# A change to a kernel

A Trainium2 kernel in raw Bass for eight cores. Each change is traced through the code before it is run; then its result is given, and at the end why.

## The inputs

From the reference program:

~~~python
kernel_name = 'mk_sandwich_d1_jaxref_1024_8fa582'
~~~

The reference program's inputs, by name, type and shape, before any split over the cores:

~~~text
L0_attn_x: float32 [8, 4096, 1024]
L0_ffn_slot_init: float32 [64, 1024]
L0_ffn_w1: float32 [2048, 512]
L0_ffn_b1: float32 [512]
L0_ffn_w2: float32 [512, 64]
L0_ffn_b2: float32 [64]
L0_ffn_tau: float32 [1]
L0_ffn_Wih: float32 [3072, 1024]
L0_ffn_Whh: float32 [3072, 1024]
L0_ffn_bih: float32 [3072]
L0_ffn_bhh: float32 [3072]
L0_ffn_wq: float32 [1024, 256]
L0_ffn_bq: float32 [256]
L0_ffn_wk: float32 [1024, 256]
L0_ffn_bk: float32 [256]
L0_ffn_wv: float32 [1024, 1024]
L0_ffn_bv: float32 [1024]
L0_ffn_ln_g: float32 [1024]
L0_ffn_ln_b: float32 [1024]
L0_ffn_wvp: float32 [1024, 1024]
L0_ffn_bvp: float32 [1024]
L0_ffn_wo: float32 [1024, 1024]
L0_ffn_bo: float32 [1024]
~~~

## The kernel

This version passes the check below. Parts that the changes do not touch are left out, as marked.

~~~python
import numpy as np
import ml_dtypes
import concourse.bass as bass
import concourse.mybir as mybir
from concourse.bass_utils import run_bass_kernel_spmd
from contextlib import ExitStack
F32 = mybir.dt.float32
BF16 = mybir.dt.bfloat16
AF = mybir.ActivationFunctionType
OP = mybir.AluOpType
AX = mybir.AxisListType.X
P = 128
NT = 32
NP = NT // 2
D = 1024
H = 512
NS = 64
DQ = 256
EPS = 1e-5
ROOT_EPS = EPS ** 0.5
NCORES = 8
NX1 = 5
GROUPS = (0, 1, 2, 3, 4, 6, 8, 10, 12, 16, 20, 24, 28, NT)
NX3 = 8
GC = 4
NW = 3
NSP = 4
NMID = 3
NCHUNK = 52
NG = NCHUNK // GC
ROWS = ("bhr", "bhz", "bhn", "bir", "biz", "bin", "bv", "g", "b", "bo")
NROW = 2 * len(ROWS)
SELECT = {"r": ("bhr", "bir"), "z": ("bhz", "biz"), "hn": ("bhn",), "in": ("bin",), "bv": ("bv",),
          "g": ("g",), "b": ("b",), "bo0": 0, "bo1": 1}
NSEL = len(SELECT)
def _build():
    nc = bass.Bass("TRN2", target_bir_lowering=False, dynamic_dma_scratch_size=4096)
    def din(name, shp, dt=F32):
        return nc.dram_tensor(name, shp, dt, kind="ExternalInput").ap()
    x_d = din("x", [NP, P, 2 * D])
    out_d = nc.dram_tensor("out", [NT * P, D], F32, kind="ExternalOutput").ap()
    w1a_d = din("w1a", [2, P, 2 * D])
    w1b_d = din("w1b", [2, P, 2 * D])
    w2_d = din("w2", [P, 4 * NS])
    b1_d = din("b1", [P, 4])
    b2_d = din("b2", [NS])
    tau_d = din("tau", [1])
    st_d = din("slotT", [P, 8 * NS])
    spk_d = din("slotP", [P, H])
    whh_d = din("whh", [3, 2, 2, P, 2 * D])
    wmid_d = din("wmid", [NG, 2, P, 2 * D])
    x2_d = nc.dram_tensor("x2", [NSP, P, 2 * D], F32, kind="Internal").ap()
    rows_d = din("rows", [NROW, H])
    bqk_d = din("bqk", [P, 12])
    cmat_d = din("c_mat", [P, 4 * P], BF16)
    ce2_d = din("c_e2", [P, NT])
    cps_d = din("c_ps", [P, P])
    csel_d = din("c_sel", [NS, NSEL * P], BF16)
    out_r = out_d.rearrange("(j p) c -> p j c", p=P)
    def row(ap, n, parts):
        return ap.rearrange("(o j) -> o j", o=1).broadcast_to((parts, n))
    es = ExitStack()
    with es:
        sbt = lambda name, shp, dt=F32: es.enter_context(nc.sbuf_tensor(name, shp, dt))
        sem = lambda name: es.enter_context(nc.semaphore(name))
        sb_x = sbt("sb_x", [P, NT * D])
        cmat = sbt("cmat", [P, 4 * P], BF16)
        c_e2 = sbt("ce2", [P, NT])
        alpha = sbt("alpha", [P, NT * NS], BF16)
        gh = sbt("gh", [P, 3 * H])
        sT = sbt("sT", [P, 8 * NS], BF16)
        w2 = sbt("w2_s", [P, 4 * NS], BF16)
        b2b = sbt("b2b", [P, NS])
        mv = sbt("mv", [P, NT * 2])
        nm = sbt("nm", [P, NT])
        r1 = sbt("r1", [P, NT])
        sq = sbt("sqs", [P, NT])
        s2 = sq
        vr = sbt("vr", [P, NT])
        r3 = vr
        half = sbt("half", [P, 4])
        nb = sbt("nb", [P, NT])
        tmp = sbt("tmp", [P, 8])
        smT = sbt("smT", [P, 8], BF16)
        smf = sbt("smf", [P, 8])
        b1c = sbt("b1c", [P, 4])
        hbias = sbt("hbias", [P, 4])
        brow = sbt("brow", [NS, H], BF16)
        csel = sbt("csel", [NS, NSEL * P], BF16)
        tau = sbt("tau_s", [P, 1])
        itau = sbt("itau", [P, 1])
        dnr = mv[:, 0:1]
        bn6 = sbt("bn6", [P, 24])
        bqk = sbt("bqk_s", [P, 12])
        wsl = sbt("wsl", [P, NW * GC * D], BF16)
        x1b = sbt("x1b", [P, NX1 * D], BF16)
        tri, upr, one, eye = (cmat[:, k * P:(k + 1) * P] for k in range(4))
        R0 = es.enter_context(nc.psum_tensor("R0", [P, D], F32))
        R1 = es.enter_context(nc.psum_tensor("R1", [P, D], F32))
        R2 = es.enter_context(nc.psum_tensor("R2", [P, D], F32))
        R3 = es.enter_context(nc.psum_tensor("R3", [P, D], F32))
        RR = [R0, R1, R2, R3]
        SI = R2[:, 0:H]
        XB = R2[:, H:D].bitcast(BF16)
        BA = R3[:, 0:H]
        BB = R3[:, H:D]
        SPARE = R0[:, H:D]
        DN = R1[:, 0:1]
        ea = ExitStack()
        sba = lambda name, shp, dt=F32: ea.enter_context(nc.sbuf_tensor(name, shp, dt))
        w1a = sba("w1a_s", [P, 8 * H], BF16)
        junk = sba("junk", [P, 2 * D], BF16)
        xT = sba("xT", [P, 2 * 8 * 2 * P], BF16)
# ... lines 114 to 117 left out
        m8 = sba("m8", [P, 16])
        zb = sba("zb", [P, 4])
        rz = sba("rz", [P, 4])
        ea.close()
        w1b = x3b[:, 4 * D:4 * D + 8 * H]
        rowf = alpha[0:NS, 16 * NS:32 * NS].bitcast(F32)
        rowh = alpha[32:64, 8 * NS:16 * NS]
# ... lines 125 to 127 left out
        sbm = lambda name, shp, dt=F32: em.enter_context(nc.sbuf_tensor(name, shp, dt))
# ... lines 129 to 150 left out
        def xs(j):
            return sb_x[:, j * D:(j + 1) * D]
        def x1s(j):
            return x1b[:, (j % NX1) * D:(j % NX1 + 1) * D]
        def x3s(j):
            return x3b[:, (j % NX3) * D:(j % NX3 + 1) * D]
        def pair(p):
            return sb_x[:, 2 * p * D:2 * (p + 1) * D]
        def slot(g):
            if NW <= g < NW + NSP:
                return pair(g - NW).bitcast(BF16)
            ten, k = ((wsl, g) if g < NW else (x1b, 0) if g == 7 else (msl, g - 8) if g < 11 else (wsl, g - 11))
            return ten[:, k * GC * D:(k + 1) * GC * D]
        def wch(c):
            return slot(c // GC)[:, (c % GC) * D:(c % GC + 1) * D]
        xTv = xT[:].rearrange("p (u c t k) -> p u c t k", u=2, t=2, k=P)
        s_xin = {a: sem(f"xin{a}") for a in (0, 1, *range(2, NT, 2))}
        s_wm = [sem(f"wm{g}") for g in range(NG)]
        s_whh = [[sem(f"whh{g}{u}") for u in range(2)] for g in range(3)]
        s_spill = [sem(f"spill{p}") for p in range(NSP)]
        s_back = [sem(f"back{p}") for p in range(NSP)]
        s_rows = [sem(f"rows{k}") for k in range(2)]
        (s_st, s_w1a, s_w1b, s_w2, s_cmat, s_e2, s_tau, s_b1, s_b2, s_sel, s_bqk, s_spk, s_ps, s_out) = (
            sem(f"d_{n}") for n in ("st", "w1a", "w1b", "w2", "cmat", "e2", "tau", "b1", "b2", "sel", "bqk",
                                    "spk", "ps", "out"))
        s_set, s_r1, s_s2, s_r3, s_x3 = (sem(n) for n in ("set", "r1", "s2", "r3", "x3"))
        s_x1 = [sem("x1even"), sem("x1odd")]
        s_bn, s_agg, s_var, s_nb, s_x2, s_xT = (sem(n) for n in ("bn", "agg", "var", "nb", "x2", "xT"))
        s_log, s_top, s_low, s_dist, s_wgt, s_al = (sem(n) for n in ("log", "top", "low", "dist", "wgt", "al"))
        s_smT, s_bhi, s_brow, s_itau, s_hbias = (sem(n) for n in ("smT", "bhi", "brow", "itau", "hbias"))
        s_cum, s_tr, s_hA, s_hB, s_lg, s_si, s_gate, s_c0 = (
            sem(n) for n in ("cum", "tr", "hA", "hB", "lg", "si", "gate", "c0"))
        s_sqc, s_sqx, s_gA, s_gB, s_exp, s_gh = (
            sem(n) for n in ("sqc", "sqx", "gA", "gB", "exp", "gh"))
        (s_dn, s_siT0, s_pr, s_pz, s_pn, s_alT, s_snT0, s_qk, s_sc, s_pv, s_ebT0, s_sco, s_gb, s_psm, s_yT0, s_pvp, s_po) = (sem("m_" + n) for n in ("dn", "siT0", "pr", "pz", "pn", "alT", "snT0", "qk", "sc", "pv", "ebT0", "sco",
                                          "gb", "psm", "yT0", "pvp", "po"))
        (s_siT, s_ebd0, s_gates, s_snT, s_qk1, s_soft, s_norm, s_yT, s_svT, s_mean, s_svd0) = (
            sem("m_" + n) for n in ("siT", "ebd0", "gates", "snT", "qk1", "soft", "norm", "yT", "svT", "mean", "svd0"))
        (s_tr_r, s_tr_z, s_tr_n, s_aT, s_eb, s_vb, s_msq, s_svf, s_svd1, s_yrs) = (
            sem("m_" + n) for n in ("tanh_r", "tanh_z", "tanh_n", "aT", "eb", "vb", "msq", "svf", "svd1",
                                    "yrs"))
        s_tp, s_tq, s_tv, s_ts, s_tf = (sem("t_" + n) for n in ("prod", "sqr", "var", "scale", "sum"))
        def group(j):
            return max(k for k, a in enumerate(GROUPS) if a <= j)
        def xin(j):
            return s_xin[j if j < 2 else j - j % 2]
        NQ = NT // 4
        LOAD_AT = {2: (2,), 4: (0, 1, 3), 5: (4, 5, 6), 7: (7,)}
        GATE_AT = {4: 0, 6: 1, 8: 2}
        turns = list(range(2 * NSP, NT)) + list(range(2 * NSP))
        def a_bank(i):
            return {NP - 3: R0[:, 0:H], NP - 2: R0[:, H:D], NP - 1: R1[:, H:D]}.get(i, BA)
        def b_bank(i):
            return R1[:, 0:H] if i == NP - 2 else BB
        def LG(i):
            return R0[:, 0:2 * NS] if i == NP - 1 else BA[:, 0:2 * NS]
        def by4(ap):
            return ap.rearrange("p (t s) -> p t s", s=NS)
        def sp_program(s):
            def load_x(a, n):
                o = a % 2 * D
                s.dma_start(out=sb_x[:, a * D:(a + n) * D], in_=x_d[a // 2, :, o:o + n * D]).then_inc(s_xin[a], 16)
# ... lines 213 to 216 left out
            load_x(6, 2)
            s.wait_ge(s_w1a, 16)
            for a in range(8, 24, 2):
                load_x(a, 2)
            def spill(p):
                s.wait_ge(s_x2, 2 * p + 2)
                s.dma_start(out=x2_d[p], in_=pair(p)).then_inc(s_spill[p], 16)
# ... lines 224 to 227 left out
            for p in range(NSP):
                spill(p)
            s.dma_start(out=bqk[:], in_=bqk_d).then_inc(s_bqk, 16)
            s.wait_ge(s_cum, NT)
            s.dma_start(out=spk, in_=spk_d).then_inc(s_spk, 16)
            s.wait_ge(s_al, NP // 2)
            s.wait_ge(s_si, NT)
            s.wait_ge(s_sqx, NT)
            s.dma_start(out=c_ps[:], in_=cps_d).then_inc(s_ps, 16)
            for p in range(NSP):
                s.wait_ge(s_spill[p], 16)
# ... lines 239 to 246 left out
            for u, j in enumerate(turns):
                s.wait_ge(s_tf, u + 1)
                s.dma_start(out=out_r[:, j, :], in_=xs(j)).then_inc(s_out, 16)
            s.wait_ge(s_out, 16 * NT)
        def pool_program(g):
            def load(name_sem, out, in_):
                g.dma_start(out=out, in_=in_).then_inc(name_sem, 16)
            def load_group(name_sem, out, in_):
                load(name_sem, out.rearrange("p (k c) -> p k c", c=2 * D), in_.rearrange("k p c -> p k c"))
            def load_whh(n):
                for u in range(2):
                    load_group(s_whh[n][u], whh_at[n][:, u * GC * D:(u + 1) * GC * D], whh_d[n, u])
            def stats_pow(k):
                a, b = GROUPS[k], GROUPS[k + 1]
                g.wait_ge(s_var, k + 1)
                g.tensor_tensor(r1[:, a:b], r1[:, a:b], half[:, 0:b - a], op=OP.pow).then_inc(s_r1, 1)
            def make_x1(j):
                if not 0 <= j < NT:
                    return
                if j in GROUPS:
                    g.wait_ge(s_r1, group(j) + 1)
                if j >= NX1:
                    g.wait_ge(s_cum, j - NX1 + 3)
                g.tensor_scalar(x1s(j), xs(j), nm[:, j:j + 1], r1[:, j:j + 1],
                                op0=OP.add, op1=OP.mult).then_inc(s_x1[j % 2], 1)
            def scale2(j):
                if not 0 <= j < NT:
                    return
                g.wait_ge(s_sqc, j + 1)
                g.tensor_tensor(s2[:, j:j + 1], s2[:, j:j + 1], half[:, 0:1], op=OP.pow).then_inc(s_s2, 1)
            def root3(j):
                if not 0 <= j < NT:
                    return
                g.wait_ge(s_sqx, j + 1)
                g.tensor_tensor(r3[:, j:j + 1], r3[:, j:j + 1], half[:, 0:1], op=OP.pow).then_inc(s_r3, 1)
            def make_x3(j):
                if not 0 <= j < NT:
                    return
                g.wait_ge(s_r3, j + 1)
                if j == 4:
                    g.wait_ge(s_c0, 1)
                if j >= NX3:
                    g.wait_ge(s_si, j - NX3 + 1)
                g.tensor_scalar(x3s(j), xs(j), nm[:, j:j + 1], r3[:, j:j + 1],
                                op0=OP.add, op1=OP.mult).then_inc(s_x3, 1)
            load(s_st, sT[:], st_d)
            g.memset(rowf, 0.0).then_inc(s_set, 1)
            g.memset(half[:], -0.5).then_inc(s_set, 1)
            g.memset(brow[:], 0.0).then_inc(s_set, 1)
            g.wait_ge(s_xin[0], 16)
            load_group(s_w1a, w1a[:], w1a_d)
# ... lines 298 to 390 left out
            load_group(s_wm[8], slot(8), wmid_d[8])
            g.wait_ge(s_lg, NP)
            load_group(s_wm[9], slot(9), wmid_d[9])
            g.wait_ge(s_si, NT)
# ... lines 395 to 405 left out
        def dve_program(v):
            def halves(j):
                if not 0 <= j < NT:
                    return
                b = bn6[:, (j % 2) * 12:(j % 2) * 12 + 12]
                v.wait_ge(xin(j), 16)
                v.bn_stats(b[:, 0:6], sb_x[:, j * D:j * D + H])
                v.bn_stats(b[:, 6:12], sb_x[:, j * D + H:(j + 1) * D]).then_inc(s_bn, 1)
            def moments(j):
                if not 0 <= j < NT:
                    return
                v.wait_ge(s_bn, j + 1)
                v.bn_aggr(mv[:, 2 * j:2 * j + 2], bn6[:, (j % 2) * 12:(j % 2) * 12 + 12]).then_inc(s_agg, 1)
            def scales(k):
                a, b = GROUPS[k], GROUPS[k + 1]
                mvp = mv[:, 2 * a:2 * b].rearrange("p (t k) -> p t k", k=2)
                v.wait_ge(s_agg, b)
                v.tensor_scalar(r1[:, a:b], mvp[:, :, 1], EPS, None, op0=OP.add)
                v.tensor_scalar(nm[:, a:b], mvp[:, :, 0], -1.0, None, op0=OP.mult).then_inc(s_var, 1)
                v.tensor_scalar(nb[:, a:b], mvp[:, :, 0], -1.0 / 32.0, ROOT_EPS / 32.0,
                                op0=OP.mult, op1=OP.add).then_inc(s_nb, 1)
            def make_x2(j):
                if not 0 <= j < NT:
                    return
                v.wait_ge(s_s2, j + 1)
                v.scalar_tensor_tensor(xs(j), RR[j % 2][:], s2[:, j:j + 1], xs(j),
                                       op0=OP.mult, op1=OP.add).then_inc(s_x2, 1)
            def evac_t(j):
                if not 0 <= j < NT:
                    return
                v.wait_ge(s_tr, j + 1)
                v.tensor_copy(xTv[:, j // 2 % 2, :, j % 2, :],
                              XB.rearrange("p (c k) -> p c k", k=P)).then_inc(s_xT, 1)
            def top(i):
                if not 0 <= i < NP:
                    return
                lg = LG(i)
                v.wait_ge(s_lg, i + 1)
                if i == 0:
                    v.wait_ge(s_b2, 16)
                v.tensor_tensor(by4(lg), by4(lg), b2b[:].unsqueeze(1).broadcast_to((P, 2, NS)),
                                op=OP.add).then_inc(s_log, 1)
            def top8(i):
                if not 0 <= i < NP:
                    return
                v.wait_ge(s_log, i + 1)
                for t2 in range(2):
                    v.max(out=m8[:, 8 * t2:8 * t2 + 8], in_=LG(i)[:, t2 * NS:(t2 + 1) * NS]).then_inc(s_top, 1)
            def lower(i):
                if not 0 <= i < NP:
                    return
                for t2 in range(2):
                    o = (2 * (i % 2) + t2) * NS
                    v.wait_ge(s_top, 2 * i + t2 + 1)
                    v.tensor_scalar(db[:, o:o + NS], LG(i)[:, t2 * NS:(t2 + 1) * NS],
                                    m8[:, 8 * t2 + 7:8 * t2 + 8], -1e30, op0=OP.is_lt, op1=OP.mult).then_inc(s_low, 1)
            def distance(i):
                if not 0 <= i < NP:
                    return
                for t2 in range(2):
                    o = (2 * (i % 2) + t2) * NS
                    v.wait_ge(s_low, 2 * i + t2 + 1)
                    v.scalar_tensor_tensor(db[:, o:o + NS], LG(i)[:, t2 * NS:(t2 + 1) * NS],
                                           m8[:, 8 * t2:8 * t2 + 1], db[:, o:o + NS],
                                           op0=OP.subtract, op1=OP.add).then_inc(s_dist, 1)
            def weigh_sum(i):
                if 0 <= i < NP and i % 2:
                    v.wait_ge(s_exp, i // 2 + 1)
                    v.tensor_reduce(zb[:], by4(eb[:]), axis=AX, op=OP.add).then_inc(s_wgt, 1)
            def weigh_over(i):
                if 0 <= i < NP and i % 2:
                    v.wait_ge(s_wgt, 2 * (i // 2) + 1)
                    v.reciprocal(rz[:], zb[:]).then_inc(s_wgt, 1)
            def weigh(i):
                if 0 <= i < NP and i % 2:
                    k = i // 2
                    v.wait_ge(s_wgt, 2 * k + 2)
                    v.tensor_tensor(by4(alpha[:, 4 * k * NS:4 * (k + 1) * NS]), by4(eb[:]),
                                    rz[:].unsqueeze(2).broadcast_to((P, 4, NS)), op=OP.mult).then_inc(s_al, 1)
            def slot_mean():
                v.wait_ge(s_st, 16)
                v.tensor_reduce(smf[:], by4(sT[:]), axis=AX, op=OP.add).then_inc(s_smT, 1)
                v.wait_ge(s_smT, 1)
                v.tensor_scalar(smT[:], smf[:], 1.0 / NS, None, op0=OP.mult).then_inc(s_smT, 1)
            def bias_rows():
                v.wait_ge(s_set, 3)
                v.wait_ge(s_rows[0], 16)
                v.wait_ge(s_rows[1], 16)
                v.tensor_copy(brow[0:32, :], rowf[0:32, :]).then_inc(s_brow, 1)
                v.tensor_copy(rowh, rowf[32:64, :]).then_inc(s_bhi, 1)
                v.wait_ge(s_bhi, 1)
                v.tensor_tensor(brow[32:64, :], rowf[32:64, :], rowh, op=OP.subtract).then_inc(s_brow, 1)
            def tau_row():
                v.wait_ge(s_tau, 16)
                v.tensor_reduce(tmp[:, 0:1], tau[:], axis=AX, op=OP.max,
                                apply_absolute_value=True).then_inc(s_itau, 1)
                v.wait_ge(s_itau, 1)
                v.tensor_scalar(tmp[:, 1:2], tmp[:, 0:1], 0.1, None, op0=OP.add).then_inc(s_itau, 1)
                v.wait_ge(s_itau, 2)
                v.reciprocal(itau[:], tmp[:, 1:2]).then_inc(s_itau, 1)
            def hidden_bias():
                v.wait_ge(s_c0, 1)
                v.wait_ge(s_b1, 16)
                v.tensor_tensor(hbias[:], SI[:, 0:4], b1c[:], op=OP.add).then_inc(s_hbias, 1)
            slot_mean()
# ... lines 511 to 539 left out
            make_x2(4)
            scales(5)
            halves(8)
            evac_t(2)
            make_x2(5)
            halves(9)
            moments(8)
            hidden_bias()
            moments(9)
            scales(6)
            halves(10)
            halves(11)
            moments(10)
            evac_t(3)
            make_x2(6)
            top(0)
            moments(11)
            top8(0)
            scales(7)
            lower(0)
            evac_t(4)
            make_x2(7)
            distance(0)
            halves(12)
            evac_t(5)
            moments(12)
            make_x2(8)
            halves(13)
            top(1)
            moments(13)
            top8(1)
            halves(14)
            lower(1)
            halves(15)
            distance(1)
            moments(14)
            evac_t(6)
            weigh_sum(1)
            moments(15)
            make_x2(9)
            weigh_over(1)
            scales(8)
            halves(16)
            make_x2(10)
            for q in range(1, NQ - 2):
                weigh(2 * q - 1)
                moments(4 * q + 12)
                evac_t(4 * q + 3)
                halves(4 * q + 13)
                top(2 * q)
                moments(4 * q + 13)
                top8(2 * q)
                halves(4 * q + 14)
                lower(2 * q)
                moments(4 * q + 14)
                distance(2 * q)
                make_x2(4 * q + 7)
                halves(4 * q + 15)
                evac_t(4 * q + 4)
                make_x2(4 * q + 8)
                moments(4 * q + 15)
                top(2 * q + 1)
                if 4 * q + 12 < NT:
                    scales(group(4 * q + 12))
                top8(2 * q + 1)
                evac_t(4 * q + 5)
                lower(2 * q + 1)
                distance(2 * q + 1)
                halves(4 * q + 16)
                evac_t(4 * q + 6)
                weigh_sum(2 * q + 1)
                make_x2(4 * q + 9)
                weigh_over(2 * q + 1)
                make_x2(4 * q + 10)
            weigh(NP - 5)
            evac_t(NT - 5)
            top(NP - 4)
            top8(NP - 4)
            lower(NP - 4)
            distance(NP - 4)
            make_x2(NT - 1)
            evac_t(NT - 4)
            evac_t(NT - 3)
            top(NP - 3)
            top8(NP - 3)
            evac_t(NT - 2)
            lower(NP - 3)
            distance(NP - 3)
            evac_t(NT - 1)
            weigh_sum(NP - 3)
            weigh_over(NP - 3)
            weigh(NP - 3)
            for i in (NP - 2, NP - 1):
                top(i)
                top8(i)
                lower(i)
                distance(i)
            weigh_sum(NP - 1)
            weigh_over(NP - 1)
            weigh(NP - 1)
            v.wait_ge(s_dn, 2)
            v.tensor_scalar(dnr, DN, 1e-8, None, op0=OP.add).then_inc(s_siT, 1)
            v.wait_ge(s_siT, 1)
            v.reciprocal(dnr, dnr).then_inc(s_siT, 1)
            v.wait_ge(s_siT, 2)
            v.wait_ge(s_si, NT)
            v.wait_ge(s_sqx, NT)
            v.tensor_scalar(snb, SI, dnr, None, op0=OP.mult).then_inc(s_siT, 1)
            def turned(dst):
                xv = XB[:, 0:4 * P].rearrange("p (k h s) -> p k h s", h=2, s=NS)
                return dst.rearrange("p (h k s) -> p k h s", h=2, k=4), xv
# ... lines 651 to 665 left out
            v.tensor_scalar(pr, pz, -0.5, 0.5, op0=OP.mult, op1=OP.add).then_inc(s_gates, 1)
            v.wait_ge(s_spk, 16)
            v.scalar_tensor_tensor(spk, pz, 1.0, spk, op0=OP.add, op1=OP.mult).then_inc(s_gates, 1)
            v.wait_ge(s_tr_n, 1)
# ... lines 670 to 677 left out
            v.wait_ge(s_qk, 1)
            v.wait_ge(s_bqk, 16)
            for k in range(2):
                v.tensor_scalar(qd[:, k * P:(k + 1) * P].rearrange("p (u s) -> p u s", s=NS),
                                R0[:, k * NS:(k + 1) * NS].unsqueeze(1).broadcast_to((P, 2, NS)), bqk[:, k:k + 1],
                                1.0 / 16.0, op0=OP.add, op1=OP.mult).then_inc(s_qk1, 1)
                v.tensor_scalar(kTs[:, k * NS:(k + 1) * NS], R0[:, (2 + k) * NS:(3 + k) * NS], bqk[:, 2 + k:3 + k],
                                None, op0=OP.add).then_inc(s_qk1, 1)
            v.wait_ge(s_sc, 1)
# ... lines 687 to 716 left out
            for m in range(2):
                v.wait_ge(s_pvp, m + 1)
                v.tensor_tensor(svT[:, m * GC * P:(m + 1) * GC * P].rearrange("p (k u s) -> p k u s", u=2, s=NS),
                                (BA, BB)[m][:, 0:GC * NS].rearrange("p (k s) -> p k s", s=NS)
                                .unsqueeze(2).broadcast_to((P, GC, 2, NS)),
                                bqk[:, 4 + m * GC:4 + (m + 1) * GC].unsqueeze(2).unsqueeze(3)
                                .broadcast_to((P, GC, 2, NS)), op=OP.add).then_inc(s_svT, 1)
            v.wait_ge(s_svf, 2)
            v.tensor_scalar(sm[:, 13:14], sm[:, 11:12], sm[:, 12:13], -1.0 / D,
# ... lines 726 to 728 left out
            for u, j in enumerate(turns):
                v.wait_ge(s_ts, u + 1)
                if j < 2 * NSP and j % 2 == 0:
                    v.wait_ge(s_back[j // 2], 16)
                v.scalar_tensor_tensor(xs(j), RR[u % 4][:], s2[:, j:j + 1], xs(j),
                                       op0=OP.mult, op1=OP.add).then_inc(s_tf, 1)
        def act_program(a):
            def load(name_sem, out, in_):
                a.dma_start(out=out, in_=in_).then_inc(name_sem, 16)
            def sq_c(j):
                if not 0 <= j < NT:
                    return
                if j == 0:
                    a.wait_ge(s_e2, 16)
                else:
                    a.wait_ge(s_sqc, j)
                a.wait_ge(s_cum, j + 1)
                a.activation(junk[:, 0:D], RR[j % 2][:], AF.Square, scale=1.0 / 32.0, bias=c_e2[:, j:j + 1],
                             accum_out=sq[:, j:j + 1]).then_inc(s_sqc, 1)
            def sq_x(j):
                if not 0 <= j < NT:
                    return
                a.wait_ge(s_x2, j + 1)
                if j in GROUPS:
                    a.wait_ge(s_nb, group(j) + 1)
                if j:
                    a.wait_ge(s_sqx, j)
                a.activation(junk[:, D:2 * D], xs(j), AF.Square, scale=1.0 / 32.0, bias=nb[:, j:j + 1],
                             accum_out=vr[:, j:j + 1]).then_inc(s_sqx, 1)
            def gelu(bank, jc):
                for q in range(2):
                    t = a.activation(htb[:, (jc + q) * 2 * P:(jc + q + 1) * 2 * P], bank[:, q * 2 * P:(q + 1) * 2 * P],
                                     AF.Gelu, bias=hbias[:, jc + q:jc + q + 1])
                return t
            def gelu_a(i):
                if 0 <= i < NP:
                    a.wait_ge(s_hA, i + 1)
                    if i == 0:
                        a.wait_ge(s_hbias, 1)
                    gelu(a_bank(i), 0).then_inc(s_gA, 1)
            def gelu_b(i):
                if 0 <= i < NP:
                    a.wait_ge(s_hB, i + 1)
                    if i == NP - 1:
                        a.wait_ge(s_lg, NP - 1)
                    gelu(b_bank(i), 2).then_inc(s_gB, 1)
            def exps(k):
                if k == 0:
                    a.wait_ge(s_itau, 3)
                a.wait_ge(s_dist, 4 * k + 4)
                a.activation(eb[:], db[:], AF.Exp, scale=itau[:]).then_inc(s_exp, 1)
            def keep_gate(g):
                a.wait_ge(s_gate, g + 1)
                a.activation(gh[:, g * H:(g + 1) * H], BB, AF.Identity).then_inc(s_gh, 1)
            a.preload_act_table(AF.Gelu)
            load(s_cmat, cmat[:], cmat_d)
            load(s_e2, c_e2[:], ce2_d)
            a.wait_ge(s_set, 1)
            for k, o in enumerate((0, 32)):
                load(s_rows[k], rowf[o:o + NROW, :], rows_d)
            a.wait_ge(s_xin[0], 16)
            load(s_tau, tau[:], row(tau_d, 1, P))
            load(s_b1, b1c[:], b1_d)
            load(s_b2, b2b[:], row(b2_d, NS, P))
            sq_c(0)
            sq_c(1)
            sq_x(0)
            sq_x(1)
            load(s_sel, csel[:], csel_d)
            sq_c(2)
            sq_c(3)
            sq_x(2)
            sq_c(4)
            sq_x(3)
            sq_c(5)
            sq_x(4)
            sq_c(6)
            gelu_a(0)
            gelu_b(0)
# ... lines 808 to 855 left out
            exps(NQ - 1)
            a.wait_ge(s_al, NP // 2)
            a.preload_act_table(AF.Exp)
            a.wait_ge(s_gates, 1)
# ... lines 860 to 864 left out
            def keep_alpha_t(q):
                a.wait_ge(s_alT, q + 1)
                a.activation(aT[:, 4 * q * P:4 * (q + 1) * P], SPARE.bitcast(BF16)[:, 0:4 * P],
                             AF.Identity).then_inc(s_aT, 1)
# ... lines 869 to 893 left out
        def pe_program(e):
            def cumsum(j):
                if not 0 <= j < NT:
                    return
                R = RR[j % 2]
                if j >= 2:
                    e.wait_ge(s_x2, j - 1)
                    for h in range(2):
                        e.matmul(R[:, h * H:(h + 1) * H], upr, x1s(j - 2)[:, h * H:(h + 1) * H],
                                 start=False, stop=False, skip_group_check=True)
                if j >= 1:
                    for h in range(2):
                        e.matmul(R[:, h * H:(h + 1) * H], one, x1s(j - 1)[:, h * H:(h + 1) * H],
                                 start=(j == 1), stop=False, skip_group_check=True)
                else:
                    e.wait_ge(s_cmat, 16)
                e.wait_ge(s_x1[j % 2], j // 2 + 1)
                e.matmul(R[:, 0:H], tri, x1s(j)[:, 0:H], start=(j == 0), stop=True, skip_group_check=True)
                e.matmul(R[:, H:D], tri, x1s(j)[:, H:D], start=(j == 0), stop=True,
                         skip_group_check=True).then_inc(s_cum, 1)
            def trans(j):
                if not 0 <= j < NT:
                    return
                e.wait_ge(s_x3, j + 1)
                if j:
                    e.wait_ge(s_xT, j)
                for dc in range(8):
                    t = e.transpose(XB[:, dc * P:(dc + 1) * P], x3s(j)[:, dc * P:(dc + 1) * P], eye)
                t.then_inc(s_tr, 1)
            def hidden(i, bank, jcs):
                for q, jc in enumerate(jcs):
                    ob = bank[:, q * 2 * P:(q + 1) * 2 * P]
                    for dc in range(8):
                        t = e.matmul(ob, w1a[:, dc * H + jc * P:dc * H + (jc + 1) * P],
                                     xT[:, (8 * (i % 2) + dc) * 2 * P:(8 * (i % 2) + dc + 1) * 2 * P],
                                     start=(q == 0 and dc == 0), stop=(dc == 7), skip_group_check=True)
                return t
            def hidden_a(i):
                if not 0 <= i < NP:
                    return
                e.wait_ge(s_xT, 2 * i + 2)
# ... lines 935 to 938 left out
                elif i:
                    e.wait_ge(s_dist, 2 * i)
                else:
                    e.wait_ge(s_w1a, 16)
                hidden(i, a_bank(i), (0, 1)).then_inc(s_hA, 1)
            def hidden_b(i):
                if not 0 <= i < NP:
                    return
                e.wait_ge(s_xT, 2 * i + 2)
                if i in GATE_AT:
                    e.wait_ge(s_gh, GATE_AT[i] + 1)
                if i == NP - 2:
                    e.wait_ge(s_x2, NT)
                elif i == NP - 1:
                    e.wait_ge(s_gB, NP - 2)
                hidden(i, b_bank(i), (2, 3)).then_inc(s_hB, 1)
            def logits(i):
                if not 0 <= i < NP:
                    return
                e.wait_ge(s_gA, i + 1)
                e.wait_ge(s_gB, i + 1)
                if i == 0:
                    e.wait_ge(s_w2, 16)
                if NP - 3 <= i < NP - 1:
                    e.wait_ge(s_dist, 2 * i)
                for t2 in range(2):
                    for jc in range(4):
                        t = e.matmul(LG(i)[:, t2 * NS:(t2 + 1) * NS],
                                     htb[:, jc * 2 * P + t2 * P:jc * 2 * P + (t2 + 1) * P],
                                     w2[:, jc * NS:(jc + 1) * NS], start=(t2 == 0 and jc == 0), stop=(jc == 3),
                                     skip_group_check=True)
                t.then_inc(s_lg, 1)
            def slot_in(j):
                if not 0 <= j < NT:
                    return
                if j % 4 == 0:
                    e.wait_ge(s_al, j // 4 + 1)
                for h in range(2):
                    t = e.matmul(SI[h * NS:(h + 1) * NS, :], alpha[:, j * NS:(j + 1) * NS],
                                 x3s(j)[:, h * H:(h + 1) * H], start=(j == 0), stop=(j == NT - 1),
                                 skip_group_check=True)
                t.then_inc(s_si, 1)
            def add_rows(out, what, first=True):
                k = list(SELECT).index(what)
                return e.matmul(out, csel[:, k * P:(k + 1) * P], brow[:], start=first, stop=False,
                                skip_group_check=True)
            def gate_h(g):
                if g == 0:
                    e.wait_ge(s_sel, 16)
                    e.wait_ge(s_brow, 2)
                add_rows(BB, ("r", "z", "hn")[g])
                for dc in range(8):
                    if dc % GC == 0:
                        e.wait_ge(s_whh[g][dc // GC], 16)
                    for h in range(2):
                        t = e.matmul(BB[h * NS:(h + 1) * NS, :], sT[:, dc * NS:(dc + 1) * NS],
                                     whh_at[g][:, dc * D + h * H:dc * D + (h + 1) * H], start=False, stop=(dc == 7),
                                     skip_group_check=True)
                t.then_inc(s_gate, 1)
            def const_sum():
                e.wait_ge(s_w1b, 16)
                e.wait_ge(s_smT, 2)
                for jc in range(4):
                    for dc in range(8):
                        t = e.matmul(SI[:, jc:jc + 1], w1b[:, dc * H + jc * P:dc * H + (jc + 1) * P], smT[:, dc:dc + 1],
                                     start=(jc == 0 and dc == 0), stop=(dc == 7), skip_group_check=True)
                t.then_inc(s_c0, 1)
            def busy(n, bank):
                for _ in range(n):
                    e.matmul(bank, one, cmat[:], start=True, stop=True, skip_group_check=True)
            def weight_sum(tiles):
                for j in tiles:
                    for h in range(2):
                        t = e.matmul(DN[h * NS:(h + 1) * NS, :], alpha[:, j * NS:(j + 1) * NS], one[:, 0:1],
                                     start=(j == 0), stop=(j == NT - 1), skip_group_check=True)
                t.then_inc(s_dn, 1)
            cumsum(0)
# ... lines 1016 to 1085 left out
            busy(12, SPARE)
            e.wait_ge(s_al, NQ)
            weight_sum(range(NT - 4, NT))
            for j in range(NT - 4, NT):
                slot_in(j)
            busy(3, SPARE)
            def proj(bank, lhs, c0, done, a=0, b=8, first=False):
                for dc in range(a, b):
                    if dc % GC == 0:
                        e.wait_ge(s_wm[(c0 + dc) // GC], 16)
                    for h in range(2):
                        t = e.matmul(bank[h * NS:(h + 1) * NS, :], lhs[:, dc * NS:(dc + 1) * NS],
                                     wch(c0 + dc)[:, h * H:(h + 1) * H], start=(first and dc == 0),
                                     stop=(dc == 7), skip_group_check=True)
                    if dc % GC == GC - 1:
                        t.then_inc(done, 1)
            def alpha_t(q):
                if q:
                    e.wait_ge(s_aT, q)
                for k in range(4):
                    t = e.transpose(SPARE.bitcast(BF16)[:, k * P:(k + 1) * P],
                                    alpha[:, (4 * q + k) * P:(4 * q + k + 1) * P], eye)
                t.then_inc(s_alT, 1)
            def turn(src, done):
                for k in range(4):
                    t = e.transpose(XB[:, k * P:(k + 1) * P], src[:, k * P:(k + 1) * P], eye)
                t.then_inc(done, 1)
# ... lines 1113 to 1138 left out
            e.matmul(R1[:, H:H + NS], qd[:, 0:P], kTs[:, 0:NS], start=True, stop=False)
            e.matmul(R1[:, H:H + NS], qd[:, P:2 * P], kTs[:, NS:2 * NS], start=False, stop=True).then_inc(s_sc, 1)
            proj(BA, snT, 28, s_pv, GC, 8)
            e.wait_ge(s_eb, 2)
# ... lines 1143 to 1147 left out
            e.wait_ge(s_vb, 1)
            e.matmul(BB, ebT[:], vb[:], start=True, stop=True).then_inc(s_sco, 1)
            add_rows(SI, "g").then_inc(s_gb, 1)
            add_rows(R1[:, 0:H], "b").then_inc(s_gb, 1)
            e.wait_ge(s_aT, 4)
            e.wait_ge(s_ps, 16)
            e.wait_ge(s_ebd0, 2)
            e.matmul(BA[:, 0:1], c_ps[:], st3[:, 3:4], start=True, stop=False, skip_group_check=True)
            busy(4, SPARE)
            e.wait_ge(s_norm, 3)
            e.matmul(R1[:, H:H + 1], c_ps[:], st3[:, 0:1], start=True, stop=True).then_inc(s_psm, 1)
            e.matmul(BA[:, 0:1], c_ps[:], st3[:, 1:2], start=False, stop=False, skip_group_check=True)
            e.wait_ge(s_norm, 4)
            e.matmul(BA[:, 0:1], c_ps[:], st3[:, 2:3], start=False, stop=True, skip_group_check=True).then_inc(s_psm, 1)
            busy(8, SPARE)
            for h in range(2):
# ... lines 1164 to 1189 left out
            for u, j in enumerate(turns):
                R = RR[u % 4]
# ... lines 1192 to 1194 left out
                for h in range(2):
                    t = e.matmul(R[:, h * H:(h + 1) * H], aT[r:r + NS, (j // 2) * P:(j // 2 + 1) * P],
                                 svd[r:r + NS, h * H:(h + 1) * H], start=True, stop=True)
                t.then_inc(s_tp, 1)
        blk = es.enter_context(nc.Block())
        @blk.sync
        def _(s):
            sp_program(s)
        @blk.gpsimd
        def _(g):
            pool_program(g)
        @blk.vector
        def _(v):
            dve_program(v)
        @blk.scalar
        def _(a):
            act_program(a)
        @blk.tensor
        def _(e):
            pe_program(e)
    return nc
def _consts():
    tri = np.triu(np.ones((P, P)))
    cm = np.concatenate([tri, np.ones((P, P)) - tri, np.ones((P, P)), np.eye(P)], axis=1)
    t = np.arange(NT * P, dtype=np.float64).reshape(NT, P).T
    e2 = (EPS ** 0.5 * (t + 1.0) / 32.0).astype(np.float32)
    k = np.arange(P) % NS
    ps = (0.5 * (k[:, None] == k[None, :])).astype(np.float32)
    sel = np.zeros((NS, NSEL, P))
    for k, what in enumerate(SELECT.values()):
        for base in (0, 32):
            if isinstance(what, int):
                sel[base + 2 * ROWS.index("bo") + what, k, :] = 1.0
                continue
            for name in what:
                for h in range(2):
                    sel[base + 2 * ROWS.index(name) + h, k, h * NS:(h + 1) * NS] = 1.0
    sel = sel.reshape(NS, NSEL * P).astype(ml_dtypes.bfloat16)
    return cm.astype(ml_dtypes.bfloat16), np.ascontiguousarray(e2), ps, sel
def _chunks(w):
    return np.ascontiguousarray(w.reshape(8, P, w.shape[1]))
def kernel(**inputs):
    nc = _build()
    f = {k.replace("L0_ffn_", ""): np.ascontiguousarray(np.asarray(v, dtype=np.float32))
         for k, v in inputs.items()}
    x = f["L0_attn_x"]
    cm, e2, ps, sel = _consts()
    pm = lambda w: np.ascontiguousarray(w.reshape(-1, P, w.shape[1]).transpose(1, 0, 2).reshape(P, -1))
    two = lambda w: np.ascontiguousarray(w.reshape(GC, 2, P, H).transpose(0, 2, 1, 3)).reshape(GC, P, D)
    twos = lambda w: np.ascontiguousarray(
        np.moveaxis(w.reshape(w.shape[:-3] + (2, 2, P, D)), -3, -2)).reshape(w.shape[:-3] + (2, P, 2 * D))
    by_pair = lambda w: np.ascontiguousarray(w.reshape(NP, 2, P, D).transpose(0, 2, 1, 3)).reshape(NP, P, 2 * D)
    wihT = f["Wih"].T
    whhT = f["Whh"].T
    wqk = np.concatenate([f["wq"], f["wk"]], axis=1)
    wmid = np.concatenate(
        [_chunks(np.ascontiguousarray(wihT[:, g * D:(g + 1) * D])) for g in range(3)]
        + [wqk.reshape(4, 2, P, H).transpose(0, 2, 1, 3).reshape(4, P, D)]
        + [_chunks(f[k]) for k in ("wv", "wvp", "wo")], axis=0)
    shared = {
        "w1a": twos(two(f["w1"][:D])), "w1b": twos(two(f["w1"][D:])), "w2": pm(f["w2"]),
        "b1": np.ascontiguousarray(f["b1"].reshape(4, P).T), "b2": f["b2"], "tau": f["tau"],
        "slotT": pm(np.ascontiguousarray(f["slot_init"].T)),
        "slotP": np.concatenate([f["slot_init"][:, :H], f["slot_init"][:, H:]], axis=0),
        "whh": twos(np.stack([_chunks(whhT[:, g * D:(g + 1) * D]) for g in range(3)]).reshape(3, 2, GC, P, D)),
        "wmid": twos(wmid.reshape(NG, GC, P, D)),
        "rows": np.concatenate([f["bhh"], f["bih"]] + [f[k] for k in ("bv", "ln_g", "ln_b", "bo")])
        .reshape(NROW, H),
        "bqk": np.ascontiguousarray(np.concatenate([f["bq"].reshape(2, P), f["bk"].reshape(2, P), f["bvp"].reshape(8, P)]).T),
        "c_mat": cm, "c_e2": e2, "c_ps": ps, "c_sel": sel,
    }
    in_maps = [dict(shared, x=by_pair(x[c])) for c in range(NCORES)]
    res = run_bass_kernel_spmd(nc, in_maps, core_ids=list(range(NCORES)))
    return np.stack([r["out"] for r in res.results], axis=0)
~~~

## The check

Each version is built for the chip and then run in the instruction-level simulator with its race detector on. The run must end, and the outputs must be finite and agree with the reference within bounds. A version can fail by a data race, a semaphore race, a deadlock, NaN or inf, wrong values, a read of memory that it has not written, or a refusal by the build. The simulator fills memory that was never written with NaN and refuses most reads of bytes that still belong to an earlier tile.

## Change 1, to the kernel above

~~~diff
--- before.py
+++ after.py
@@ -29,9 +29,9 @@
 NCHUNK = 52
 NG = NCHUNK // GC
 ROWS = ("bhr", "bhz", "bhn", "bir", "biz", "bin", "bv", "g", "b", "bo")
-NROW = 2 * len(ROWS)
+NROW = 2 * len(ROWS) + 1
 SELECT = {"r": ("bhr", "bir"), "z": ("bhz", "biz"), "hn": ("bhn",), "in": ("bin",), "bv": ("bv",),
-          "g": ("g",), "b": ("b",), "bo0": 0, "bo1": 1}
+          "g": ("g",), "b": ("b",), "bo0": 0, "bo1": 1, "b2": 2}
 NSEL = len(SELECT)
 def _build():
     nc = bass.Bass("TRN2", target_bir_lowering=False, dynamic_dma_scratch_size=4096)
@@ -43,7 +43,6 @@
     w1b_d = din("w1b", [2, P, 2 * D])
     w2_d = din("w2", [P, 4 * NS])
     b1_d = din("b1", [P, 4])
-    b2_d = din("b2", [NS])
     tau_d = din("tau", [1])
     st_d = din("slotT", [P, 8 * NS])
     spk_d = din("slotP", [P, H])
@@ -70,7 +69,6 @@
         gh = sbt("gh", [P, 3 * H])
         sT = sbt("sT", [P, 8 * NS], BF16)
         w2 = sbt("w2_s", [P, 4 * NS], BF16)
-        b2b = sbt("b2b", [P, NS])
         mv = sbt("mv", [P, NT * 2])
         nm = sbt("nm", [P, NT])
         r1 = sbt("r1", [P, NT])
@@ -170,13 +168,13 @@
         s_spill = [sem(f"spill{p}") for p in range(NSP)]
         s_back = [sem(f"back{p}") for p in range(NSP)]
         s_rows = [sem(f"rows{k}") for k in range(2)]
-        (s_st, s_w1a, s_w1b, s_w2, s_cmat, s_e2, s_tau, s_b1, s_b2, s_sel, s_bqk, s_spk, s_ps, s_out) = (
-            sem(f"d_{n}") for n in ("st", "w1a", "w1b", "w2", "cmat", "e2", "tau", "b1", "b2", "sel", "bqk",
+        (s_st, s_w1a, s_w1b, s_w2, s_cmat, s_e2, s_tau, s_b1, s_sel, s_bqk, s_spk, s_ps, s_out) = (
+            sem(f"d_{n}") for n in ("st", "w1a", "w1b", "w2", "cmat", "e2", "tau", "b1", "sel", "bqk",
                                     "spk", "ps", "out"))
         s_set, s_r1, s_s2, s_r3, s_x3 = (sem(n) for n in ("set", "r1", "s2", "r3", "x3"))
         s_x1 = [sem("x1even"), sem("x1odd")]
         s_bn, s_agg, s_var, s_nb, s_x2, s_xT = (sem(n) for n in ("bn", "agg", "var", "nb", "x2", "xT"))
-        s_log, s_top, s_low, s_dist, s_wgt, s_al = (sem(n) for n in ("log", "top", "low", "dist", "wgt", "al"))
+        s_top, s_low, s_dist, s_wgt, s_al = (sem(n) for n in ("top", "low", "dist", "wgt", "al"))
         s_smT, s_bhi, s_brow, s_itau, s_hbias = (sem(n) for n in ("smT", "bhi", "brow", "itau", "hbias"))
         s_cum, s_tr, s_hA, s_hB, s_lg, s_si, s_gate, s_c0 = (
             sem(n) for n in ("cum", "tr", "hA", "hB", "lg", "si", "gate", "c0"))
@@ -436,19 +434,12 @@
                 v.wait_ge(s_tr, j + 1)
                 v.tensor_copy(xTv[:, j // 2 % 2, :, j % 2, :],
                               XB.rearrange("p (c k) -> p c k", k=P)).then_inc(s_xT, 1)
-            def top(i):
-                if not 0 <= i < NP:
-                    return
-                lg = LG(i)
-                v.wait_ge(s_lg, i + 1)
-                if i == 0:
-                    v.wait_ge(s_b2, 16)
-                v.tensor_tensor(by4(lg), by4(lg), b2b[:].unsqueeze(1).broadcast_to((P, 2, NS)),
-                                op=OP.add).then_inc(s_log, 1)
             def top8(i):
                 if not 0 <= i < NP:
                     return
-                v.wait_ge(s_log, i + 1)
+                v.wait_ge(s_lg, i + 1)
+                if i == NP - 1:
+                    v.wait_ge(s_dist, 2 * i)
                 for t2 in range(2):
                     v.max(out=m8[:, 8 * t2:8 * t2 + 8], in_=LG(i)[:, t2 * NS:(t2 + 1) * NS]).then_inc(s_top, 1)
             def lower(i):
@@ -552,7 +543,6 @@
             moments(10)
             evac_t(3)
             make_x2(6)
-            top(0)
             moments(11)
             top8(0)
             scales(7)
@@ -565,7 +555,6 @@
             moments(12)
             make_x2(8)
             halves(13)
-            top(1)
             moments(13)
             top8(1)
             halves(14)
@@ -586,7 +575,6 @@
                 moments(4 * q + 12)
                 evac_t(4 * q + 3)
                 halves(4 * q + 13)
-                top(2 * q)
                 moments(4 * q + 13)
                 top8(2 * q)
                 halves(4 * q + 14)
@@ -598,7 +586,6 @@
                 evac_t(4 * q + 4)
                 make_x2(4 * q + 8)
                 moments(4 * q + 15)
-                top(2 * q + 1)
                 if 4 * q + 12 < NT:
                     scales(group(4 * q + 12))
                 top8(2 * q + 1)
@@ -613,14 +600,12 @@
                 make_x2(4 * q + 10)
             weigh(NP - 5)
             evac_t(NT - 5)
-            top(NP - 4)
             top8(NP - 4)
             lower(NP - 4)
             distance(NP - 4)
             make_x2(NT - 1)
             evac_t(NT - 4)
             evac_t(NT - 3)
-            top(NP - 3)
             top8(NP - 3)
             evac_t(NT - 2)
             lower(NP - 3)
@@ -630,7 +615,6 @@
             weigh_over(NP - 3)
             weigh(NP - 3)
             for i in (NP - 2, NP - 1):
-                top(i)
                 top8(i)
                 lower(i)
                 distance(i)
@@ -789,7 +773,6 @@
             a.wait_ge(s_xin[0], 16)
             load(s_tau, tau[:], row(tau_d, 1, P))
             load(s_b1, b1c[:], b1_d)
-            load(s_b2, b2b[:], row(b2_d, NS, P))
             sq_c(0)
             sq_c(1)
             sq_x(0)
@@ -959,13 +942,18 @@
                 e.wait_ge(s_gB, i + 1)
                 if i == 0:
                     e.wait_ge(s_w2, 16)
+                    e.wait_ge(s_sel, 16)
+                    e.wait_ge(s_brow, 2)
                 if NP - 3 <= i < NP - 1:
                     e.wait_ge(s_dist, 2 * i)
+                k = list(SELECT).index("b2")
+                e.matmul(LG(i)[:, 0:2 * NS], csel[:, k * P:(k + 1) * P], brow[:, 0:2 * NS], start=True, stop=False,
+                         skip_group_check=True)
                 for t2 in range(2):
                     for jc in range(4):
                         t = e.matmul(LG(i)[:, t2 * NS:(t2 + 1) * NS],
                                      htb[:, jc * 2 * P + t2 * P:jc * 2 * P + (t2 + 1) * P],
-                                     w2[:, jc * NS:(jc + 1) * NS], start=(t2 == 0 and jc == 0), stop=(jc == 3),
+                                     w2[:, jc * NS:(jc + 1) * NS], start=False, stop=(jc == 3),
                                      skip_group_check=True)
                 t.then_inc(s_lg, 1)
             def slot_in(j):
@@ -983,9 +971,6 @@
                 return e.matmul(out, csel[:, k * P:(k + 1) * P], brow[:], start=first, stop=False,
                                 skip_group_check=True)
             def gate_h(g):
-                if g == 0:
-                    e.wait_ge(s_sel, 16)
-                    e.wait_ge(s_brow, 2)
                 add_rows(BB, ("r", "z", "hn")[g])
                 for dc in range(8):
                     if dc % GC == 0:
@@ -1253,13 +1238,13 @@
         + [_chunks(f[k]) for k in ("wv", "wvp", "wo")], axis=0)
     shared = {
         "w1a": twos(two(f["w1"][:D])), "w1b": twos(two(f["w1"][D:])), "w2": pm(f["w2"]),
-        "b1": np.ascontiguousarray(f["b1"].reshape(4, P).T), "b2": f["b2"], "tau": f["tau"],
+        "b1": np.ascontiguousarray(f["b1"].reshape(4, P).T), "tau": f["tau"],
         "slotT": pm(np.ascontiguousarray(f["slot_init"].T)),
         "slotP": np.concatenate([f["slot_init"][:, :H], f["slot_init"][:, H:]], axis=0),
         "whh": twos(np.stack([_chunks(whhT[:, g * D:(g + 1) * D]) for g in range(3)]).reshape(3, 2, GC, P, D)),
         "wmid": twos(wmid.reshape(NG, GC, P, D)),
-        "rows": np.concatenate([f["bhh"], f["bih"]] + [f[k] for k in ("bv", "ln_g", "ln_b", "bo")])
-        .reshape(NROW, H),
+        "rows": np.concatenate([f["bhh"], f["bih"]] + [f[k] for k in ("bv", "ln_g", "ln_b", "bo")]
+                               + [np.tile(f["b2"], H // NS)]).reshape(NROW, H),
         "bqk": np.ascontiguousarray(np.concatenate([f["bq"].reshape(2, P), f["bk"].reshape(2, P), f["bvp"].reshape(8, P)]).T),
         "c_mat": cm, "c_e2": e2, "c_ps": ps, "c_sel": sel,
     }
~~~

### Trace

1. The hunks, in the diff's order.
 - `NROW` goes from 20 to 21, and `SELECT` gains `"b2": 2`, so `NSEL` goes from 9 to 10.
 - DRAM input `b2` and SBUF tensor `b2b` go.
 - Semaphores `s_b2` and `s_log` go.
 - `top(i)` goes. `top8(i)` waits `s_lg >= i+1`, and at i=15 also `s_dist >= 30`. All `top` calls go.
 - The ACT load of `b2b` goes.
 - `logits` waits `s_sel` and `s_brow` at i=0, and starts with a `csel` x `brow` matmul into `LG(i)[:, 0:128]`. The four-chunk matmuls become `start=False`.
 - `gate_h(0)` loses its two waits.
 - Host: `rows` gains `np.tile(f["b2"], H // NS)`, and `b2` leaves `shared`.

2. Host shapes. bhh and bih give 3072 each and the four vectors 1024 each, so 10240. The tile adds 64*8 = 512, so 10752 = 21*512, which matches `reshape(NROW, H)`. Row 20 holds b2 repeated eight times.

3. Selector. `_consts` takes the integer branch: `base + 2*ROWS.index("bo") + what` = base+18+2, so rows 20 and 52 of selector 9, all 128 columns set to one. `bo` uses rows 18 and 19, so nothing overlaps. The product is out[p,n] = brow[20,n] + brow[52,n], for n in 0..127, that is b2 twice, once per t2. The other selectors have zero in rows 20 and 52.

4. Are rows 20 and 52 of `brow` filled? `rowf` has 64 partitions and 1024 bf16 = 512 fp32 columns. The loads write `rowf[o:o+21]` for o=0 and 32, thus 0..20 and 32..52, after `a.wait_ge(s_set, 1)` has ordered the zero memset. `bias_rows` copies partitions 0..31 and makes the remainder on 32..63, so row 52 is b2 minus its bf16 rounding. The sum of the two parts errs only near 2^-17 of b2, small beside the bf16 operands of the logits.

5. Space. `csel` grows by 128*2 = 256 bytes per partition; `b2b` frees 64*4 = 256 bytes. The sum is unchanged.

6. Name counts. The DMA tuple has 13 targets and 13 names (st, w1a, w1b, w2, cmat, e2, tau, b1, sel, bqk, spk, ps, out). The other tuple has five and five. No printed line still names `b2b`, `s_b2`, `s_log` or `top(`.

7. Accumulation in `logits`. The Trainium skill's PSUM page says that a `first_mm` matmul clears the bits of its whole bank over the quadrants it writes, and that a later matmul without it adds where the bit is set. The bias matmul has M=128, so all four quadrants, and writes columns 0..127, setting their bits. The eight following matmuls are all `start=False`: t2=0 adds to 0..63, t2=1 to 64..127. Each column ends at b2 plus four chunks. No second start lies in the group. The output is 512 bytes in one bank. Both operands are bf16 on partitions 0..63, the form `add_rows` has.

8. What does the new start destroy in the bank? For i up to 14 the bank is BA. Up to i=12, hidden data in it was read by `gelu_a(i)`, and `e.wait_ge(s_gA, i + 1)` precedes. For i=13 and 14, `e.wait_ge(s_dist, 2 * i)` stands before the bias matmul, so DVE has finished reading the earlier logits in BA. For i=15 the bank is the first of R0, last read through `gelu_a(13)`, covered by `logits(13)` waiting `s_gA >= 14`. For ordinary i the `elif i` of `hidden_a` waits `s_dist >= 2i` first. The special case before it is left out.

9. Can `logits(0)` wait for ever on `s_brow` or `s_sel`? The `csel` load is issued by ACT after `sq_x(1)`, ahead of `gelu_a(0)`, which `logits(0)` needs anyway. The `bias_rows` call is in left-out DVE lines. The printed DVE sequence from `make_x2(4)` to the last `weigh` has no such call, and `rowf` shares bytes with `alpha`, so a call after the last `weigh` would find its own input overwritten. The call therefore precedes `make_x2(4)` and `top8(0)`. Its inputs are early Pool memsets and early ACT loads. No cycle appears.

10. Is `gate_h(0)` safe without its waits? `hidden_b(4)` waits `s_gh >= 1`, so the gate lies before it. `hidden_b(i)` has no wait of its own for `gelu_b(i-1)` on BB, nor has `gate_h`; the `s_gB` wait in `logits` is the printed order for that bank. The gate on BB thus belongs after `logits(3)`, hence after `logits(0)` has waited for both. The calls themselves are left out.

11. `m8` reuse. `top8(i)` overwrites `m8`, which `distance(i-1)` reads. Before, `top` and its `s_log` stood between them. Now `s_lg >= i+1` must imply `s_dist >= 2i`. At i=1, `hidden_a(1)` waits 2; at i=8, 16; at 13 and 14 `logits` waits 26 and 28. At i=15 neither printed wait applies, as LG moved to R0, and the added `v.wait_ge(s_dist, 2 * i)` asks for 30, which `distance(14)` delivers earlier on the same queue. Closed without deadlock.

12. Did `top` order anything else? Besides the `s_tr` wait of `evac_t` itself, an `s_lg` wait ahead of it on DVE covers the PE reads of `xT`. `evac_t(4)` reuses the buffer of pair 0, which `s_lg >= 1` covers: `top8(0)` is before it. For `evac_t(6)` the value is 2: `top8(1)` is before. In trip q, for `evac_t(4q+4)` it is 2q+1, and `top8(2q)` is before; for `evac_t(4q+6)` it is 2q+2, and `top8(2q+1)` is before. For q=5 these are evac 24 and 26 with top8 10 and 11. In the tail, `evac_t(28)` follows `top8(12)` and `evac_t(30)` follows `top8(13)`. Between each old `top` and its `top8` stood only `moments` or `scales`, which touch no `xT`.

13. `bn6` reuse with `top` gone. `halves(14)` overwrites the half read by `moments(12)`; `moments(13)` waits `s_bn >= 14`, incremented by `halves(13)`, behind `moments(12)` on the strict FIFO. `halves(15)` follows `lower(1)`, whose `s_top` wait lies beyond `moments(13)`. In trip q=1, `halves(18)` follows the `s_bn >= 18` wait of `moments(17)`, behind `moments(16)`. Closed.

14. `db` reuse. `lower(2)` follows `weigh_sum(1)`, which waits `s_exp >= 1`, so Exp has read `db`. For pair 14, `weigh_sum(13)` precedes. Nothing there used `s_log`.

15. Bank conflicts. `top8`, `lower` and `distance` read BA while PE waits on `s_dist`. While DVE reads BA for i=14, `logits(15)` writes R0's first bank. For i=15, `busy` uses SPARE, R0's second bank. DVE now makes fewer PSUM accesses than before.

16. Weighing. Shapes, selector, accumulation and space agree. The riskiest new access is PE's early read of `brow` and `csel` in `logits(0)`, closed by `e.wait_ge(s_brow, 2)` and `e.wait_ge(s_sel, 16)`. Next is the `m8` overwrite at i=15, closed by the added `s_dist` wait. What remains is the left-out call order and a rare change of the eighth-largest choice by rounding. The forecast is a pass.

Verdict before the run: it passes the check (chance of passing: 91 in 100).

### Result

The version passed the check. It also gave the right result on a Trainium2 chip.

## Why change 1 passed

A near version failed with a data race:

~~~text
RaceCondition: Single-core race (core 0)
WRITE(m8) without proper synchronization with prior op READ(m8) which is DVE instruction #318, but this WRITE is only synchronized with DVE instructions through #317.
Prior Instruction I-1223 : DVE TensorScalarPtr out=[dt.float32@db_set:[[256, 128], [1, 64]]] in=[dt.float32@R3_set:[[1024, 128], [1, 64]], dt.float32@m8_set:[[16, 128], [1, 1]], dt.float32@db_set:[[256, 128], [1, 64]]] op0=AluOpType.subtract reverse0=False op1=AluOpType.add reverse1=False apply_transpose=False is_tensor_scalar_addr=False is_scalar_tensor_tensor=True is_tensor_tensor_scan=False negate_second_output=False  update:S[dist]++1
[cut]
~~~

From that version to this one:

~~~diff
--- before.py
+++ after.py
@@ -439,4 +439,6 @@
                     return
                 v.wait_ge(s_lg, i + 1)
+                if i == NP - 1:
+                    v.wait_ge(s_dist, 2 * i)
                 for t2 in range(2):
                     v.max(out=m8[:, 8 * t2:8 * t2 + 8], in_=LG(i)[:, t2 * NS:(t2 + 1) * NS]).then_inc(s_top, 1)
~~~

The weakest place is the reuse of `m8`. `top8(i)` overwrites it with `v.max`, while `distance(i-1)` reads it. In the earlier kernel `top` and `top8` waited on `s_lg` and then `s_log`, and the detector took the DVE reads as finished.

With `top` gone, `top8(i)` keeps only `v.wait_ge(s_lg, i + 1)`. For ordinary i that is enough, because PE reached `s_lg` only after `s_dist >= 2 * i`, in `hidden_a` or, for 13 and 14, in `logits`. At i=15 `LG(i)` moves to `R0`, and `if NP - 3 <= i < NP - 1` excludes 15, so no printed PE wait carries `distance(14)`. The added `v.wait_ge(s_dist, 2 * i)` asks for 30, which the two instructions of `distance(14)` complete.

The near version lacks just those two lines. Its message names a write of `m8` ordered only through DVE instruction #317, against a read by #318, which updates `S[dist]`. That reader takes its logits from `R3`, so it belongs to a pair before 15. That it is the first half of `distance(14)` is likely. The fix is limited to i=15, and the first `v.max` of `top8(15)` writes `m8[:, 0:8]`, where that half reads `m8[:, 0:1]`. #317 is then the second instruction of `lower(14)`, whose completion `distance(14)` already awaits through `s_low >= 30`.

The rule, from the message, is that queue order on DVE does not count as completion. The skill's Vector page agrees that its drain is no data fence.

The trace in hindsight. Step 11 decided it: it found that i=15 has no printed PE wait on `s_dist` and closed it with the added wait for 30.

Step 13 holds. `moments(13)` waits for `s_bn >= 14`, which `halves(13)` increments after `moments(12)` in the same in-order queue, and that wait stands before `halves(14)`. A wait for a later DVE instruction covers the earlier ones, which is the kind of proof that `s_log` gave for `m8`, and the pass agrees.

Steps 8, 9, 10 and 11 rested partly on left-out lines: the special branch of `hidden_a`, the place of `bias_rows`, and the calls of `gate_h` and `logits`. The passing result settles those doubts, and the chip's output was right too.

To carry over. When an instruction is removed between a Vector read and a later Vector overwrite of the same buffer, find the semaphore that still proves the read complete, and check the iterations where the PSUM bank changes separately.
